# A change to a kernel

A Trainium2 kernel in raw Bass. Each change is traced through the code before it is run; then its result is given, and at the end why.

## The inputs

The reference program's inputs, by name, type and shape:

~~~text
x: float32 [128, 128, 256]
ctx_1024: float32 [128, 128, 256]
mask_1x1xSxS2_ik1: int32 [1, 1, 128, 128]
L0_attn_Wq: float32 [256, 256]
L0_attn_bq: float32 [256]
L0_attn_Wk: float32 [256, 256]
L0_attn_bk: float32 [256]
L0_attn_Wv: float32 [256, 256]
L0_attn_bv: float32 [256]
L0_attn_Wo: float32 [256, 256]
L0_attn_bo: float32 [256]
L0_xattn_wq_w: float32 [256, 256]
L0_xattn_wq_b: float32 [256]
L0_xattn_wk_w: float32 [256, 256]
L0_xattn_wk_b: float32 [256]
L0_xattn_wv_w: float32 [256, 256]
L0_xattn_wv_b: float32 [256]
L0_xattn_wo_w: float32 [256, 256]
L0_xattn_wo_b: float32 [256]
L0_ffn_W_fc: float32 [1024, 256]
L0_ffn_ln_w: float32 [1024]
L0_ffn_ln_b: float32 [1024]
L0_ffn_W_proj: float32 [256, 1024]
~~~

## The kernel

This version passes the check below. Parts that the changes do not touch are left out, as marked.

~~~python
from contextlib import ExitStack
import concourse.bass as bass
from concourse import mybir
F32, F16, BF16, I32 = mybir.dt.float32, mybir.dt.float16, mybir.dt.bfloat16, mybir.dt.int32
ALU = mybir.AluOpType
ACT = mybir.ActivationFunctionType
AX = mybir.AxisListType
P = 128
B, S, D = 128, 128, 256
H = 16
HD = D // H
F = 1024
G = 4
NG = B // G
T = G * S
KT = D // P
FT = F // P
PAIRS = H // 2
HALF = 64
STACK = 3 * HD
QUADS = H // 4
VW = 32
WS = 8.0
SHIFT = WS * WS
EXP_SCALE = 1.0 / (HD ** 0.5 * SHIFT)
LN_EPS = 1e-5
GAMMA_EPS = 1e-6
MASKED = 1e-9
NEG = -1e30
HI, LO = 0, 1
SPLITS = ((HI, HI), (LO, HI), (HI, LO))
SQ, SK, SV, SO, XQ, XK, XV, XO = range(8)
STACK_DMAS = 3 * FT
class Inputs:
    def __init__(self, x, ctx, mask, sWq, sbq, sWk, sbk, sWv, sbv, sWo, sbo,
                 xWq, xbq, xWk, xbk, xWv, xbv, xWo, xbo, Wfc, lnw, lnb, Wp):
        self.x, self.ctx, self.mask = x, ctx, mask
        self.weights = [sWq, sWk, sWv, sWo, xWq, xWk, xWv, xWo]
        self.qk_biases = [sbq, sbk, xbq, xbk]
        self.v_biases, self.o_biases = [sbv, xbv], [sbo, xbo]
        self.Wfc, self.lnw, self.lnb, self.Wp = Wfc, lnw, lnb, Wp
class Shared:
    def __init__(self, sb):
        self.WT = sb("WT", [P, 8, 2, KT, D], F16)
        self.wfcT = sb("wfcT", [P, KT, F], F16)
        self.wpT = sb("wpT", [P, FT, D], F16)
        self.bcol = sb("bcol", [P, 4, KT])
        self.boB = sb("boB", [P, 2, D])
        self.lnwB = sb("lnwB", [P, F])
        self.c2B = sb("c2B", [P, D])
        self.ident = sb("ident", [P, P])
        self.ident16 = sb("ident16", [P, P], F16)
        self.identb = sb("identb", [P, P], BF16)
        self.mhalf = sb("mhalf", [P, G])
        self.eps = sb("eps", [P, G])
        self.maskB4 = sb("maskB4", [P, 4, S], BF16)
        self.maskBT4 = sb("maskBT4", [P, G, S], BF16)
        self.maskcT = sb("maskcT", [P, S])
        self.cntW = sb("cntW", [P, 1])
        self.mfloor = sb("mfloor", [P, 1])
def allocators(nc, stack, program):
    sb = lambda name, shape, dt=F32: stack.enter_context(nc.sbuf_tensor(name, shape, dt))
    ps = lambda name, shape, dt=F32: stack.enter_context(nc.psum_tensor(name, shape, dt))
    sem = lambda name: program.enter_context(nc.semaphore(name))
    return sb, ps, sem
def wait(engine, sem, count):
    if not isinstance(count, int) or count > 0:
        engine.wait_ge(sem, count)
def decoder_layer_kernel(nc, ins, out):
    x2_dram = nc.dram_tensor("x2_scratch", (B, S, D), F32, kind="Internal").ap()
    with ExitStack() as stack:
        sb, _, _ = allocators(nc, stack, stack)
        sh = Shared(sb)
        setup(nc, stack, ins, sh)
        attention(nc, stack, ins, sh, x2_dram)
        ffn(nc, stack, sh, x2_dram, out)
def setup(nc, program, ins, sh):
    WT, wfcT, wpT, bcol, boB, lnwB, c2B = sh.WT, sh.wfcT, sh.wpT, sh.bcol, sh.boB, sh.lnwB, sh.c2B
    ident, ident16, identb, mhalf = sh.ident, sh.ident16, sh.identb, sh.mhalf
    maskB4, maskBT4, maskcT, cntW, mfloor = sh.maskB4, sh.maskBT4, sh.maskcT, sh.cntW, sh.mfloor
    with ExitStack() as stack:
        sb, ps, sem = allocators(nc, stack, program)
# ... lines 83 to 94 left out
        nthr = sb("nthr", [P, 2])
        imask = sb("imask", [P, S], I32)
        maskc = sb("maskc", [P, S])
        bank = ps("setup_bank", [P, 8, 512])
        w_in = sem("w_in")
        f_in, small_in, mask_in = sem("f_in"), sem("small_in"), sem("mask_in")
        zeroed, consts = sem("zeroed"), sem("consts")
        w_T, w_hi, w_lo = sem("w_T"), sem("w_hi"), sem("w_lo")
        abs_done, total_done, gamma_done, thr_done = sem("abs_done"), sem("total_done"), sem("gamma_done"), sem("thr_done")
        neg_done, tern_done, f_T, f_out = sem("neg_done"), sem("tern_done"), sem("f_T"), sem("f_out")
        lnb_done, c2_mm, c2_done = sem("lnb_done"), sem("c2_mm"), sem("c2_done")
        m_done, mc_done, m_T, m_out, cnt_done = sem("m_done"), sem("mc_done"), sem("m_T"), sem("m_out"), sem("cnt_done")
        scaled, bv_split, bo_mm, bo_done = sem("scaled"), sem("bv_split"), sem("bo_mm"), sem("bo_done")
        NSMALL = 4 + 2 + 2 + 1 + 1
        with nc.Block() as block:
            @block.sync
            def _(sp):
                for n, w in enumerate(ins.weights):
                    sp.dma_start(wnat[:, n], w.rearrange("(m p) i -> p m i", p=P)).then_inc(w_in, 16)
                for n, b in enumerate(ins.qk_biases):
                    sp.dma_start(bcol[:, n], b.rearrange("(m p) -> p m", p=P), allow_slow_non_contiguous=True).then_inc(small_in, 16)
                for n, b in enumerate(ins.v_biases):
                    sp.dma_start(bv_col[:, n * KT:(n + 1) * KT], b.rearrange("(m p) -> p m", p=P), allow_slow_non_contiguous=True).then_inc(small_in, 16)
                sp.dma_start(lnb_col[:, :], ins.lnb.rearrange("(t p) -> p t", p=P), allow_slow_non_contiguous=True).then_inc(small_in, 16)
            @block.scalar
            def _(act):
                act.dma_start(fnat[:, 0], ins.Wfc.rearrange("(t p) d -> p t d", p=P)).then_inc(f_in, 16)
                act.dma_start(fnat[:, 1], ins.Wp.rearrange("(t p) h -> p t h", p=P)).then_inc(f_in, 16)
                act.dma_start(imask[:, :], ins.mask[0, 0]).then_inc(mask_in, 16)
                for n in range(2):
                    act.dma_start(boB[:, n], ins.o_biases[n].partition_broadcast(P)).then_inc(small_in, 16)
                act.dma_start(lnwB[:, :], ins.lnw.partition_broadcast(P)).then_inc(small_in, 16)
                act.wait_ge(f_in, 32)
                for n in range(2):
                    if n:
                        act.wait_ge(abs_done, n)
                    nc.scalar.activation(junk[:, :], fnat[:, n], ACT.Abs, accum_out=asum[:, n:n + 1]).then_inc(abs_done, 1)
                for n in range(8):
                    act.wait_ge(w_T, n + 1)
                    nc.scalar.activation(WT[:, n, HI], bank[:, n, :].rearrange("p (k o) -> p k o", k=KT),
                                         ACT.Copy, scale=WS).then_inc(w_hi, 1)
            @block.gpsimd
            def _(pool):
                for t in (ident, ident16, identb):
                    nc.gpsimd.memset(t[:, :], 0.0).then_inc(zeroed, 1)
                nc.gpsimd.memset(ones[:, :], 1.0).then_inc(zeroed, 1)
                nc.gpsimd.memset(mhalf[:, :], -0.5).then_inc(zeroed, 1)
                nc.gpsimd.memset(sh.eps[:, :], LN_EPS).then_inc(zeroed, 1)
                pool.wait_ge(zeroed, 6)
                for t in (ident, ident16, identb):
                    nc.gpsimd.affine_select(out=t[:, :], in_=t[:, :], compare_op=ALU.not_equal, fill=1.0,
                                            base=0, pattern=[[-1, P]], channel_multiplier=1).then_inc(consts, 1)
            @block.vector
            def _(dve):
                dve.wait_ge(total_done, 1)
                nc.vector.tensor_scalar(thr[:, :], bank[:, 7, 0:2], 1.0 / (F * D), GAMMA_EPS, ALU.mult, ALU.add).then_inc(gamma_done, 1)
                dve.wait_ge(gamma_done, 1)
                nc.vector.tensor_scalar(nthr[:, :], thr[:, :], -0.5, None, ALU.mult).then_inc(thr_done, 1)
                dve.wait_ge(thr_done, 1)
                nc.vector.tensor_scalar(thr[:, :], thr[:, :], 0.5, None, ALU.mult).then_inc(thr_done, 1)
                dve.wait_ge(thr_done, 2)
                for n in range(2):
                    nc.vector.tensor_scalar(neg[:, n], fnat[:, n], nthr[:, n:n + 1], None, ALU.is_lt).then_inc(neg_done, 1)
                for n in range(2):
                    dve.wait_ge(neg_done, n + 1)
                    nc.vector.scalar_tensor_tensor(fnat[:, n], fnat[:, n], thr[:, n:n + 1], neg[:, n],
                                                   ALU.is_gt, ALU.subtract).then_inc(tern_done, 1)
                for n in range(8):
                    dve.wait_ge(w_hi, n + 1)
                    nc.vector.scalar_tensor_tensor(WT[:, n, LO].rearrange("p k o -> p (k o)"), bank[:, n, :], WS,
                                                   WT[:, n, HI].rearrange("p k o -> p (k o)"),
                                                   ALU.mult, ALU.subtract).then_inc(w_lo, 1)
                dve.wait_ge(small_in, 16 * NSMALL)
                nc.vector.tensor_scalar(bcol[:, :, :], bcol[:, :, :], WS, None, ALU.mult).then_inc(scaled, 1)
                for c in range(2 * KT):
                    last = nc.vector.tensor_copy(bvB[:, HI, c], bv_col[:, c:c + 1].broadcast_to([P, P]))
                last.then_inc(bv_split, 1)
                dve.wait_ge(bv_split, 1)
                for c in range(2 * KT):
                    last = nc.vector.tensor_tensor(bvB[:, LO, c], bv_col[:, c:c + 1].broadcast_to([P, P]), bvB[:, HI, c], ALU.subtract)
                last.then_inc(bv_split, 1)
                for t in range(FT):
                    last = nc.vector.tensor_copy(lnbB[:, t], lnb_col[:, t:t + 1].broadcast_to([P, P]))
                last.then_inc(lnb_done, 1)
                for kt in range(KT):
                    dve.wait_ge(f_T, kt + 1)
                    nc.vector.tensor_copy(wfcT[:, kt].rearrange("p (a h) -> p a h", a=2), bank[:, 2 * kt:2 * kt + 2, :]).then_inc(f_out, 1)
                dve.wait_ge(f_T, KT + 1)
                nc.vector.tensor_copy(wpT[:, :, :].rearrange("p (a t) d -> p a (t d)", a=4), bank[:, 4:8, :]).then_inc(f_out, 1)
                nc.vector.tensor_copy(wpT32[:, :, :].rearrange("p (a t) d -> p a (t d)", a=4), bank[:, 4:8, :]).then_inc(f_out, 1)
                dve.wait_ge(c2_mm, 1)
                nc.vector.tensor_copy(c2B[:, :], bank[:, 0, 0:D]).then_inc(c2_done, 1)
                dve.wait_ge(bo_mm, 1)
                nc.vector.scalar_tensor_tensor(boB[:, :, :].rearrange("p n d -> p (n d)"), bank[:, 2, :], 1.0 / WS,
                                               boB[:, :, :].rearrange("p n d -> p (n d)"), ALU.mult, ALU.add).then_inc(bo_done, 1)
                dve.wait_ge(mask_in, 16)
                nc.vector.tensor_copy(maskc[:, :], imask[:, :]).then_inc(m_done, 1)
                dve.wait_ge(m_done, 1)
                nc.vector.tensor_scalar(maskc[:, :], maskc[:, :], 0.0, None, ALU.is_equal).then_inc(mc_done, 1)
                dve.wait_ge(mc_done, 1)
                nc.vector.tensor_reduce(cntW[:, :], maskc[:, :], AX.X, ALU.add).then_inc(cnt_done, 1)
                for n in range(4):
                    nc.vector.tensor_scalar(maskB4[:, n], maskc[:, :], NEG, None, ALU.mult)
                dve.wait_ge(cnt_done, 1)
                nc.vector.tensor_scalar(mfloor[:, :], cntW[:, :], 0.0, NEG, ALU.is_le, ALU.mult).then_inc(cnt_done, 1)
                dve.wait_ge(cnt_done, 2)
                nc.vector.tensor_scalar(mfloor[:, :], mfloor[:, :], MASKED * HD ** 0.5 * SHIFT, None, ALU.add).then_inc(cnt_done, 1)
                nc.vector.tensor_scalar(cntW[:, :], cntW[:, :], WS, None, ALU.mult).then_inc(cnt_done, 1)
                dve.wait_ge(m_T, 1)
                nc.vector.tensor_copy(maskcT[:, :], bank[:, 1, 0:S]).then_inc(m_out, 1)
                for n in range(G):
                    nc.vector.tensor_scalar(maskBT4[:, n], bank[:, 1, 0:S], NEG, None, ALU.mult).then_inc(m_out, 1)
            @block.tensor
            def _(pe):
                pe.wait_ge(consts, 3)
                pe.wait_ge(abs_done, 2)
                nc.tensor.matmul(bank[:, 7, 0:2], ones[:, :], asum[:, :], start=True, stop=True).then_inc(total_done, 1)
                pe.wait_ge(gamma_done, 1)
                pe.wait_ge(w_in, 16 * 8)
                for n in range(8):
                    for mt in range(KT):
                        for kt in range(KT):
                            last = nc.tensor.transpose(bank[:, n, kt * D + mt * P:kt * D + (mt + 1) * P],
                                                       wnat[:, n, mt, kt * P:(kt + 1) * P], ident[:, :])
                    last.then_inc(w_T, 1)
                pe.wait_ge(w_lo, 8)
                pe.wait_ge(tern_done, 2)
                fc = fnat[:, 0].rearrange("p (t d) -> p t d", t=FT)
                pj = fnat[:, 1].rearrange("p (t h) -> p t h", t=KT)
                for kt in range(KT):
                    for t in range(FT):
                        last = nc.tensor.transpose(bank[:, 2 * kt + t // 4, (t % 4) * P:(t % 4 + 1) * P],
                                                   fc[:, t, kt * P:(kt + 1) * P], ident[:, :])
                    last.then_inc(f_T, 1)
                for t in range(FT):
                    for m in range(KT):
                        o = (t % 2) * D + m * P
                        last = nc.tensor.transpose(bank[:, 4 + t // 2, o:o + P], pj[:, m, t * P:(t + 1) * P], ident[:, :])
                last.then_inc(f_T, 1)
                pe.wait_ge(f_out, 4)
                pe.wait_ge(lnb_done, 1)
                for t in range(FT):
                    last = nc.tensor.matmul(bank[:, 0, 0:D], lnbB[:, t], wpT32[:, t], start=(t == 0), stop=(t == FT - 1))
                last.then_inc(c2_mm, 1)
                pe.wait_ge(bv_split, 2)
                for n, wo in enumerate((SO, XO)):
                    for m, (a, wp) in enumerate(SPLITS):
                        for kt in range(KT):
                            last = nc.tensor.matmul(bank[:, 2, n * D:(n + 1) * D], bvB[:, a, n * KT + kt], WT[:, wo, wp, kt],
                                                    start=(m == 0 and kt == 0), stop=(m == 2 and kt == KT - 1))
                last.then_inc(bo_mm, 1)
                pe.wait_ge(mc_done, 1)
                nc.tensor.transpose(bank[:, 1, 0:S], maskc[:, :], ident[:, :]).then_inc(m_T, 1)
class Chain:
    def __init__(self, name, sb, ps, sem, first_weight, prob):
        n = name
        self.cross = name == "cross"
# ... lines 252 to 265 left out
        self.stk = sb(n + "_stk", [P, 2, FT // 2, KT, T], F16)
        self.vals = sb(n + "_vals", [P, G, H, VW])
        self.prob = prob
# ... lines 269 to 271 left out
        self.negmT = sb(n + "_negmT", [H, T], F16)
        self.rec = sb(n + "_rec", [P, QUADS, G * 4])
        self.att = sb(n + "_att", [P, G, D])
        self.asp = sb(n + "_asp", [P, 2, G, D], F16)
        self.ahl = sb(n + "_ahl", [P, 2, KT, T], F16)
        self.bk = ps(n + "_bk", [P, 4, 512])
# ... lines 278 to 297 left out
        self.negm_ready = sem(n + "_negm_ready")
        self.mT_ready = sem(n + "_mT_ready")
        self.mT_out = sem(n + "_mT_out")
        self.m_in = sem(n + "_m_in")
        self.st_mm = sem(n + "_st_mm")
        self.exp_done = sem(n + "_exp_done")
        self.pv_done = sem(n + "_pv_done")
# ... lines 305 to 317 left out
def attention(nc, program, ins, sh, x2_dram):
# ... lines 319 to 321 left out
    with ExitStack() as stack:
        sb, ps, sem = allocators(nc, stack, program)
        prob = sb("prob", [P, 2, 4, T])
        slf = Chain("self", sb, ps, sem, 0, prob)
        crs = Chain("cross", sb, ps, sem, 4, prob)
# ... lines 327 to 338 left out
        u_mm, ue_ready, stored = sem("u_mm"), sem("ue_ready"), sem("stored")
        def present(g):
            return g if not isinstance(g, int) or 0 <= g < NG else None
        def step(slot, i):
            slot(crs, slf, present(i - 1), present(i), present(i + 1), present(i))
            slot(slf, crs, present(i + 1), present(i - 1), present(i), present(i + 2))
        def steps(engine, slot):
            for i in range(-2, 2):
                step(slot, i)
            with engine.Fori(2, NG - 2) as i:
                step(slot, i)
            for i in range(NG - 2, NG + 1):
                step(slot, i)
        def out_bank(ch, qd):
            return ch.bk[:, 2, :] if qd == QUADS - 1 else (slf if ch.cross else crs).bk[:, 2 + qd % 2, :]
        def turned_bank(ch, qd):
            return ch.bk[:, 1, :] if qd == QUADS - 1 else (slf if ch.cross else crs).bk[:, (0, 1, 3)[qd], :]
        def stack_rows(sp, ch, g, block, heads):
            parts, done, count = ((slice(1, 3), ch.qk_hi, 4), (slice(0, 3, 2), ch.qk_lo, 2), (slice(1, 4, 2), ch.qk_lo, 4))[block]
            if not heads:
                return
            sp.wait_ge(done, 4 * g + count)
            for j in heads:
                rows, to = slice(HD * j, HD * j + HD), HALF * (j % 2) + HD * block
                sp.dma_start(ch.stk[to:to + HD, :, j // 2], ch.qk[rows, parts]).then_inc(ch.stacked, 16)
        EARLY = {slf: 3, crs: 4}
        def sp_slot(sp, y, x, att, tail, proj, norm):
            if x.cross and proj is not None and present(proj + 1) is not None:
                ctx_group = ctx_groups[proj + 1]
                sp.wait_ge(cs_lo, proj + 1)
                sp.dma_start(cin[:, :, :], ctx_group).then_inc(c_loaded, 16)
            early = EARLY[x]
            if proj is not None:
                stack_rows(sp, x, proj, 0, range(early))
            if att is not None:
                sp.wait_ge(y.mT_out, att + 1)
                for r in range(2):
                    sp.dma_start(y.stk[HALF * r + STACK:HALF * (r + 1), 0].rearrange("p a k t -> p (a k) t"),
                                 y.negmT[:, :].unsqueeze(1).broadcast_to([H, PAIRS, T])).then_inc(y.m_in, 16)
            if proj is not None:
                stack_rows(sp, x, proj, 0, range(early, FT))
                stack_rows(sp, x, proj, 1, range(FT))
                stack_rows(sp, x, proj, 2, range(FT))
                if not x.cross and present(proj + 1) is not None:
                    x_group = x_groups[proj + 1]
                    sp.wait_ge(slf.xb_ready, proj + 1)
                    sp.dma_start(slf.src[:, :, :], x_group).then_inc(slf.loaded, 16)
            if x.cross and tail is not None:
                x2_group = x2_groups[tail]
                sp.wait_ge(crs.y_ready, tail + 1)
                sp.dma_start(x2_group, crs.att[:, :, :]).then_inc(stored, 16)
        FIRST, LAST = slice(0, D - 4 * HD), slice(D - 4 * HD, D)
        def pool_slot(pool, y, x, att, tail, proj, norm):
            def deviations():
                if norm is not None:
                    pool.wait_ge(y.var_ready, norm + 1)
                    wait(pool, y.xn_ready, norm)
                    nc.gpsimd.tensor_tensor(y.rstd[:, :], y.ve[:, :], sh.mhalf[:, :], ALU.pow).then_inc(y.rstd_ready, 1)
            def lo(src, split, hi_ready, lo_ready, count, cols=slice(0, D)):
                pool.wait_ge(hi_ready, count)
                nc.gpsimd.tensor_tensor(split[:, LO, :, cols], src[:, :, cols], split[:, HI, :, cols],
                                        ALU.subtract).then_inc(lo_ready, 1)
# ... lines 401 to 406 left out
            if tail is not None:
                pool.wait_ge(x.xb_ready, tail + 1)
                if not x.cross:
                    wait(pool, crs.xb_ready, tail)
                pool.wait_ge(x.op_out, tail + 1)
                y_out = crs.att if x.cross else crs.src
# ... lines 413 to 425 left out
        def qk_bank(ch, n):
            return ch.bk[:, ch.pb + n % 2, :]
        def act_qk(act, ch, g, n):
            act.wait_ge(ch.qk_mm, 4 * g + n + 1)
            if n == 0:
                wait(act, ch.stacked, 16 * STACK_DMAS * g)
            act.activation(ch.qk[:, 1 + n // 2, n % 2], qk_bank(ch, n), ACT.Identity,
                           bias=sh.bcol[:, 2 * ch.which + n // 2, n % 2:n % 2 + 1]).then_inc(ch.qk_hi, 1)
        def act_slot(y, x, att, tail, proj, norm):
            act = nc.scalar
            def both(turned, hl, bank, ready, g):
                if g is not None:
                    act.wait_ge(turned, g + 1)
                    act.activation(hl[:, :].rearrange("p a k t -> p a (k t)"), x.bk[:, bank:bank + 2, :].bitcast(F16),
                                   ACT.Copy).then_inc(ready, 1)
            def split_context():
                if norm is not None:
                    act.wait_ge(c_loaded, 16 * norm + 16)
                    act.activation(cs[:, HI], cin[:, :, :], ACT.Copy).then_inc(cs_hi, 1)
            def split_norm():
                if norm is not None:
                    act.wait_ge(y.xn_ready, norm + 1)
                    act.activation(y.xs[:, HI], y.xn[:, :, :], ACT.Copy).then_inc(y.xs_hi, 1)
            def split_outputs(ch, g, quads, cols):
                if g is not None:
                    act.wait_ge(ch.ao_ready, 4 * g + quads)
                    act.activation(ch.asp[:, HI, :, cols], ch.att[:, :, cols], ACT.Copy).then_inc(ch.as_hi, 1)
            def tiles(*some):
                if proj is not None:
                    for n in some:
                        act_qk(act, x, proj, n)
            def values_out():
                if proj is not None:
                    for n in range(2):
                        act.wait_ge(x.v_mm, 2 * proj + n + 1)
                        act.activation(x.vals[:, 2 * n:2 * n + 2, :, 0:HD].rearrange("p b h d -> p (b h) d"),
                                       x.bk[:, x.pb + n, :].rearrange("p (a d) -> p a d", d=HD), ACT.Copy).then_inc(x.v_ready, 1)
            def products_out():
                if tail is not None:
                    act.wait_ge(x.op_mm, tail + 1)
                    act.activation(x.att[:, :, :].rearrange("p b d -> p (b d)"), x.bk[:, x.tb:x.tb + 2, :].rearrange("p a d -> p (a d)"),
                                   ACT.Copy, scale=1.0 / WS).then_inc(x.op_out, 1)
            if x.cross:
                both(x.xT_ready, x.xhl, x.pb, x.xhl_ready, proj)
# ... lines 470 to 479 left out
            if att is not None:
                if y.cross:
                    act.wait_ge(earg_ready, att + 1)
                    act.activation(ew[:, :, :].rearrange("p b h -> p (b h)"), earg[:, :], ACT.Exp, scale=HD ** -0.5).then_inc(ew_ready, 1)
                act.wait_ge(y.mT_ready, att + 1)
                wait(act, y.m_in, 32 * att)
                act.activation(y.negmT[:, :], y.bk[0:H, 0, 0:T // 2].bitcast(F16), ACT.Copy).then_inc(y.mT_out, 1)
            if x.cross:
                values_out()
                if att is None:
                    products_out()
            else:
                products_out()
                values_out()
            if att is not None:
                for n in range(H):
                    qd = n // 4
                    if n == 4 and x.cross:
                        products_out()
                    if n == 8 and y.cross:
                        split_context()
                    if n == (12 if y.cross else 8):
                        split_norm()
                    if n % 4 == 0 and qd > 1:
                        act.wait_ge(y.pv_done, 4 * att + qd - 1)
                    act.wait_ge(y.st_mm, 16 * att + n + 1)
                    act.activation(y.prob[:, qd % 2, n % 4], y.bk[:, n % 4, :], ACT.Exp, scale=EXP_SCALE).then_inc(y.exp_done, 1)
                act.wait_ge(y.pv_done, 4 * att + QUADS)
                act.wait_ge(y.o_out, 4 * att + QUADS - 1)
                act.activation(y.oT[:, QUADS - 1], out_bank(y, QUADS - 1), ACT.Copy).then_inc(y.o_out, 1)
# ... lines 510 to 514 left out
        def dve_qk(dve, ch, g, n):
            dve.wait_ge(ch.qk_hi, 4 * g + n + 1)
            dve.scalar_tensor_tensor(ch.qk[:, 3 * (n // 2), n % 2], qk_bank(ch, n),
                                     sh.bcol[:, 2 * ch.which + n // 2, n % 2:n % 2 + 1],
                                     ch.qk[:, 1 + n // 2, n % 2], ALU.add, ALU.subtract).then_inc(ch.qk_lo, 1)
        def dve_max(dve, ch, g, m):
            dve.wait_ge(ch.s_mm, 8 * g + m + 1)
            o = 2 * (m % 2)
            dve.tensor_reduce(ch.mx[:, 8 * m:8 * m + 8].rearrange("p (j r) -> p r j", r=2),
                              ch.bk[:, o:o + 2, :].rearrange("p r (j k) -> p r j k", j=4), AX.X, ALU.max).then_inc(ch.max_done, 1)
        def dve_normalise(dve, ch, g, qd):
            dve.wait_ge(ch.oT_ready, 4 * g + qd + 1)
            o = turned_bank(ch, qd).rearrange("p (b h c) -> p b h c", b=G, h=4)[:, :, :, 0:HD + 1]
            if qd == 0:
                if ch.cross:
                    wait(dve, stored, 16 * g)
                else:
                    wait(dve, ch.y_ready, g)
            if ch.cross:
                if qd == 0:
                    dve.wait_ge(ue_ready, 2 * g + 2)
                    dve.wait_ge(ecnt_ready, g + 1)
                dve.tensor_tensor(total[:, qd], o, ue[:, :, 4 * qd:4 * qd + 4, :], ALU.add).then_inc(ch.den_ready, 1)
# ... lines 538 to 545 left out
        def dve_slot(y, x, att, tail, proj, norm):
            dve = nc.vector
            def maxima(*eights):
                if att is not None:
                    for m in eights:
                        dve_max(dve, y, att, m)
            def tiles(*some):
                if proj is not None:
                    for n in some:
                        dve_qk(dve, x, proj, n)
# ... lines 556 to 608 left out
            if att is not None:
# ... lines 610 to 614 left out
                dve_normalise(dve, y, att, QUADS - 2)
        def tile_product(ch, bank, w, tile, moving):
            for n, (a, wp) in enumerate(SPLITS):
                for kt in range(KT):
                    last = nc.tensor.matmul(ch.bk[:, bank, :], sh.WT[:, w, wp, kt, tile * P:(tile + 1) * P], moving[:, a, kt, :],
                                            start=(n == 0 and kt == 0), stop=(n == 2 and kt == KT - 1))
            return last
        def token_product(ch, bank, w, b, tokens):
            for n, (a, wp) in enumerate(SPLITS):
                for kt in range(KT):
                    last = nc.tensor.matmul(ch.bk[:, bank, (b % 2) * D:(b % 2 + 1) * D], tokens[:, a, kt, b * S:(b + 1) * S],
                                            sh.WT[:, w, wp, kt, :], start=(n == 0 and kt == 0), stop=(n == 2 and kt == KT - 1))
            return last
        def turn_split(ch, bank, split):
            for part in (HI, LO):
                out = ch.bk[:, bank + part, :].bitcast(F16)
                for kt in range(KT):
                    for b in range(G):
                        at = kt * T + b * S
                        last = nc.tensor.transpose(out[:, at:at + S], split[:, part, b, kt * P:(kt + 1) * P], sh.ident16[:, :])
            return last
        def pe_scores(pe, ch, g, m):
            b, eight = divmod(m, 2)
            if m == 0:
                pe.wait_ge(ch.stacked, 16 * STACK_DMAS * (g + 1))
                pe.wait_ge(ch.v_ready, 2 * g + 2)
                wait(pe, ch.op_out, g)
            if m > 1:
                pe.wait_ge(ch.max_done, 8 * g + m - 1)
            if ch.cross:
                for r in range(2):
                    pe.matmul(ch.bk[:, 2 * (m % 2) + r, :], sh.identb[:, :], sh.maskB4[:, :, :], start=True, stop=False, skip_group_check=True)
            for j in range(4):
                for r in range(2):
                    rows = slice(HALF * r, HALF * r + STACK)
                    last = pe.matmul(ch.bk[:, 2 * (m % 2) + r, j * S:(j + 1) * S], ch.stk[rows, 0, j, eight, b * S:(b + 1) * S],
                                     ch.stk[rows, 1, j, eight, b * S:(b + 1) * S], start=not ch.cross, stop=True, skip_group_check=True)
            last.then_inc(ch.s_mm, 1)
        def pe_shifted(pe, ch, g, n):
            if n == 0:
                pe.wait_ge(ch.m_in, 32 * (g + 1))
            if n in (2, 3) and ch.cross:
                pe.wait_ge(ue_ready, 2 * g + n - 1)
            if n > 3:
                pe.wait_ge(ch.exp_done, 16 * g + n - 3)
            if ch.cross:
                pe.matmul(ch.bk[:, n % 4, :], sh.identb[:, :], sh.maskBT4[:, :, :], start=True, stop=False, skip_group_check=True)
            rows = slice(HALF * (n % 2), HALF * (n % 2 + 1))
            for b in range(G):
                last = pe.matmul(ch.bk[:, n % 4, b * S:(b + 1) * S], ch.stk[rows, 1, n // 2 % 4, n // 8, b * S:(b + 1) * S],
                                 ch.stk[rows, 0, n // 2 % 4, n // 8, b * S:(b + 1) * S], start=not ch.cross, stop=True, skip_group_check=True)
            last.then_inc(ch.st_mm, 1)
        def pe_values(pe, ch, g, qd):
            pe.wait_ge(ch.exp_done, 16 * g + 4 * qd + 4)
            if qd == 2:
                pe.wait_ge(ch.o_out, 4 * g + 1)
            for b in range(G):
                for jq in range(4):
                    last = pe.matmul(out_bank(ch, qd)[32 * jq:32 * jq + VW, b * S:(b + 1) * S], ch.vals[:, b, 4 * qd + jq, :],
                                     ch.prob[:, qd % 2, jq, b * S:(b + 1) * S], start=True, stop=True, skip_group_check=True)
            last.then_inc(ch.pv_done, 1)
        def pe_turn_outputs(pe, ch, g, qd):
            pe.wait_ge(ch.o_out, 4 * g + qd + 1)
            for b in range(G):
                last = pe.transpose(turned_bank(ch, qd)[:, b * S:(b + 1) * S], ch.oT[:, qd, b * S:(b + 1) * S], sh.ident[:, :])
            last.then_inc(ch.oT_ready, 1)
        def pe_slot(y, x, att, tail, proj, norm):
            pe = nc.tensor
            other = chl if x.cross else x.xhl
            def scores(*eights):
                if att is not None:
                    for m in eights:
                        if m == 1 and tail is not None:
                            pe.wait_ge(x.ao_ready, 4 * tail + 3)
                        pe_scores(pe, y, att, m)
            def tiles(*some):
                if proj is not None:
                    for n in some:
                        if n > 1:
                            pe.wait_ge(x.qk_lo, 4 * proj + n - 1)
                        tile_product(x, x.pb + n % 2, (x.wq, x.wk)[n // 2], n % 2, other if n > 1 else x.xhl).then_inc(x.qk_mm, 1)
            def values():
                if proj is not None:
                    for b in range(G):
                        if b % 2 == 0:
                            pe.wait_ge(x.qk_lo, 4 * proj + 3 + b // 2)
                        last = token_product(x, x.pb + b // 2, x.wv, b, other)
                        if b % 2:
                            last.then_inc(x.v_mm, 1)
            def products(*batches):
                if tail is not None:
                    if 0 in batches:
                        pe.wait_ge(x.ahl_ready, tail + 1)
                    for b in batches:
                        last = token_product(x, x.tb + b // 2, x.wo, b, x.ahl)
                        if b == G - 1:
                            last.then_inc(x.op_mm, 1)
            def turn_input():
                pe.wait_ge(x.xs_lo, proj + 1)
                turn_split(x, x.pb, x.xs).then_inc(x.xT_ready, 1)
            def turn_att():
                if tail is not None:
                    pe.wait_ge(x.as_lo, 2 * tail + 2)
                    turn_split(x, x.tb, x.asp).then_inc(x.aT_ready, 1)
            def turn_maxima():
                if att is not None:
                    pe.wait_ge(y.negm_ready, att + 1)
                    for b in range(G):
                        last = pe.transpose(y.bk[0:H, 0, b * S // 2:(b + 1) * S // 2].bitcast(F16), y.negm[:, b * H:(b + 1) * H], sh.ident16[:, :])
                    last.then_inc(y.mT_ready, 1)
# ... lines 725 to 783 left out
                        last.then_inc(u_mm, 1)
            if att is not None:
                for qd in range(QUADS):
                    for n in range(4 * qd, 4 * qd + 4):
                        pe_shifted(pe, y, att, n)
                        if n == 3 and x.cross:
                            products(3)
                    if qd == 1:
                        if proj is not None:
# ... lines 793 to 803 left out
        with nc.Block() as block:
            @block.sync
            def _(sp):
                sp.dma_start(slf.src[:, :, :], x_groups[0]).then_inc(slf.loaded, 16)
                sp.dma_start(cin[:, :, :], ctx_groups[0]).then_inc(c_loaded, 16)
                sp.wait_ge(primed, 8)
                steps(sp, lambda *a: sp_slot(sp, *a))
                sp.wait_ge(stored, 16 * NG)
            @block.gpsimd
            def _(pool):
                for ch in (slf, crs):
                    nc.gpsimd.memset(ch.vals[:, :, :, :], 0.0).then_inc(primed, 1)
                    nc.gpsimd.memset(ch.stk[:, 1], 0.0).then_inc(primed, 1)
                for r in range(2):
                    pool.wait_ge(primed, 4 + 2 * r)
                    for ch in (slf, crs):
                        nc.gpsimd.affine_select(out=ch.stk[:, 1], in_=ch.stk[:, 1], compare_op=ALU.not_equal, fill=SHIFT,
                                                base=-(HALF * r + STACK + r), pattern=[[-2, FT // 2], [-FT, KT], [0, T]],
                                                channel_multiplier=1).then_inc(primed, 1)
                for ch in (slf, crs):
                    nc.gpsimd.memset(ch.vals[:, :, :, HD:HD + 1], WS).then_inc(primed, 1)
                steps(pool, lambda *a: pool_slot(pool, *a))
            @block.scalar
            def _(act):
                act.wait_ge(primed, 10)
                steps(act, act_slot)
            @block.vector
            def _(dve):
                steps(dve, dve_slot)
            @block.tensor
            def _(pe):
                steps(pe, pe_slot)
def ffn(nc, program, sh, x2_dram, out):
    x2_groups = x2_dram.rearrange("(n b) s d -> n s b d", b=G)
    out_groups = out.rearrange("(n b) s d -> n s b d", b=G)
    BODY = 2 * G
    HF = F // 2
    with ExitStack() as stack:
        sb, ps, sem = allocators(nc, stack, program)
# ... lines 843 to 875 left out
        def here(k):
            return not isinstance(k, int) or 0 <= k < B
        def steps(engine, body):
            for i in (-1, 0):
                body(i)
            with engine.Fori(1, B // BODY - 2) as i:
                body(i)
            for i in range(B // BODY - 2, B // BODY + 1):
                body(i)
        def sp_body(sp, i):
            for half in range(2):
                s = 2 * i + half
                if here(4 * s - 4):
                    out_group = out_groups[s - 1]
                    sp.wait_ge(y_ready, 4 * s)
                    sp.dma_start(out_group, y[:, 1 - half]).then_inc(stored[1 - half], 16)
                if here(4 * s) and here(4 * s + 8):
                    x2_group = x2_groups[s + 2]
                    sp.wait_ge(xc_ready, s + 1)
                    sp.dma_start(src[:, half], x2_group).then_inc(loaded[half], 16)
# ... lines 896 to 1026 left out
            def _(sp):
                for n in range(2):
                    sp.dma_start(src[:, n], x2_groups[n]).then_inc(loaded[n], 16)
                steps(sp, lambda i: sp_body(sp, i))
                for n in range(2):
                    sp.wait_ge(stored[n], 16 * (NG // 2))
            @block.gpsimd
            def _(pool):
                steps(pool, pool_body)
            @block.scalar
            def _(act):
                steps(act, act_body)
            @block.vector
            def _(dve):
                steps(dve, dve_body)
            @block.tensor
            def _(pe):
                steps(pe, pe_body)
INPUTS = ("x", "ctx_1024", "mask_1x1xSxS2_ik1",
# ... lines 1046 to 1048 left out
def kernel(**inputs):
# ... lines 1050 to 1054 left out
    for name in INPUTS:
        a = np.ascontiguousarray(inputs[name])
        arrays["in_" + name] = a
        aps.append(nc.dram_tensor("in_" + name, a.shape, mybir.dt.from_np(a.dtype), kind="ExternalInput").ap())
    out = nc.dram_tensor("out_0", (B, S, D), F32, kind="ExternalOutput").ap()
# ... lines 1060 to 1063 left out
~~~

## The check

Each version is built for the chip and then run in the instruction-level simulator with its race detector on. The run must end, and the outputs must be finite and agree with the reference within bounds. A version can fail by a data race, a semaphore race, a deadlock, NaN or inf, wrong values, a read of memory that it has not written, or a refusal by the build. The simulator fills memory that was never written with NaN and refuses most reads of bytes that still belong to an earlier tile. The race detector takes semaphore waits and drains, with what follows from them, as order. Queue order serves between TensorE's matmuls and transposes, except in the row-tile case below; on another engine it does not order a compute instruction's write after an earlier compute instruction's read, whatever the distance. It also counts as data races, when nothing orders them, two engines on one PSUM bank and 32-partition quadrant, reads included; two matmuls from different row tiles of one tiling mode into one bank and quadrant; and two Pool instructions in which different Q7 cores both read or both write the same 16 partitions, the cores being counted from each operand's start partition. A wait on an engine's compute instruction covers its earlier compute instructions. Most reads of SBUF or PSUM bytes last written under another tensor's name are refused, padding included.

## Change 1, to the kernel above

~~~diff
--- before.py
+++ after.py
@@ -298,7 +298,7 @@
         self.negm_ready = sem(n + "_negm_ready")
         self.mT_ready = sem(n + "_mT_ready")
         self.mT_out = sem(n + "_mT_out")
-        self.m_in = sem(n + "_m_in")
+        self.m_in = [sem(n + "_m_in_first"), sem(n + "_m_in_last")]
         self.st_mm = sem(n + "_st_mm")
         self.exp_done = sem(n + "_exp_done")
         self.pv_done = sem(n + "_pv_done")
@@ -361,22 +361,13 @@
             for j in heads:
                 rows, to = slice(HD * j, HD * j + HD), HALF * (j % 2) + HD * block
                 sp.dma_start(ch.stk[to:to + HD, :, j // 2], ch.qk[rows, parts]).then_inc(ch.stacked, 16)
-        EARLY = {slf: 3, crs: 4}
         def sp_slot(sp, y, x, att, tail, proj, norm):
             if x.cross and proj is not None and present(proj + 1) is not None:
                 ctx_group = ctx_groups[proj + 1]
                 sp.wait_ge(cs_lo, proj + 1)
                 sp.dma_start(cin[:, :, :], ctx_group).then_inc(c_loaded, 16)
-            early = EARLY[x]
             if proj is not None:
-                stack_rows(sp, x, proj, 0, range(early))
-            if att is not None:
-                sp.wait_ge(y.mT_out, att + 1)
-                for r in range(2):
-                    sp.dma_start(y.stk[HALF * r + STACK:HALF * (r + 1), 0].rearrange("p a k t -> p (a k) t"),
-                                 y.negmT[:, :].unsqueeze(1).broadcast_to([H, PAIRS, T])).then_inc(y.m_in, 16)
-            if proj is not None:
-                stack_rows(sp, x, proj, 0, range(early, FT))
+                stack_rows(sp, x, proj, 0, range(FT))
                 stack_rows(sp, x, proj, 1, range(FT))
                 stack_rows(sp, x, proj, 2, range(FT))
                 if not x.cross and present(proj + 1) is not None:
@@ -482,8 +473,14 @@
                     act.wait_ge(earg_ready, att + 1)
                     act.activation(ew[:, :, :].rearrange("p b h -> p (b h)"), earg[:, :], ACT.Exp, scale=HD ** -0.5).then_inc(ew_ready, 1)
                 act.wait_ge(y.mT_ready, att + 1)
-                wait(act, y.m_in, 32 * att)
+                for kt in range(KT):
+                    wait(act, y.m_in[kt], 32 * att)
                 act.activation(y.negmT[:, :], y.bk[0:H, 0, 0:T // 2].bitcast(F16), ACT.Copy).then_inc(y.mT_out, 1)
+                act.wait_ge(y.mT_out, att + 1)
+                for kt in range(KT):
+                    for r in range(2):
+                        act.dma_start(y.stk[HALF * r + STACK:HALF * (r + 1), 0, :, kt],
+                                      y.negmT[:, :].unsqueeze(1).broadcast_to([H, FT // 2, T])).then_inc(y.m_in[kt], 16)
             if x.cross:
                 values_out()
                 if att is None:
@@ -492,18 +489,18 @@
                 products_out()
                 values_out()
             if att is not None:
-                for n in range(H):
-                    qd = n // 4
-                    if n == 4 and x.cross:
+                for p in range(PAIRS):
+                    qd, two = p // 2, 2 * (p % 2)
+                    if p == 2 and x.cross:
                         products_out()
-                    if n == 8 and y.cross:
+                    if p == 4 and y.cross:
                         split_context()
-                    if n == (12 if y.cross else 8):
+                    if p == (6 if y.cross else 4):
                         split_norm()
-                    if n % 4 == 0 and qd > 1:
+                    if p % 2 == 0 and qd > 1:
                         act.wait_ge(y.pv_done, 4 * att + qd - 1)
-                    act.wait_ge(y.st_mm, 16 * att + n + 1)
-                    act.activation(y.prob[:, qd % 2, n % 4], y.bk[:, n % 4, :], ACT.Exp, scale=EXP_SCALE).then_inc(y.exp_done, 1)
+                    act.wait_ge(y.st_mm, 8 * att + p + 1)
+                    act.activation(y.prob[:, qd % 2, two:two + 2], y.bk[:, two:two + 2, :], ACT.Exp, scale=EXP_SCALE).then_inc(y.exp_done, 1)
                 act.wait_ge(y.pv_done, 4 * att + QUADS)
                 act.wait_ge(y.o_out, 4 * att + QUADS - 1)
                 act.activation(y.oT[:, QUADS - 1], out_bank(y, QUADS - 1), ACT.Copy).then_inc(y.o_out, 1)
@@ -633,6 +630,12 @@
                         at = kt * T + b * S
                         last = nc.tensor.transpose(out[:, at:at + S], split[:, part, b, kt * P:(kt + 1) * P], sh.ident16[:, :])
             return last
+        def add_mask(pe, ch, bank, mask):
+            for turn in range(2):
+                for r in range(2):
+                    rows = slice(HALF * r, HALF * (r + 1))
+                    pe.matmul(ch.bk[:, bank + (r + turn) % 2, :], sh.identb[rows, :], mask[rows, :, :],
+                              start=(turn == 0), stop=False, skip_group_check=True)
         def pe_scores(pe, ch, g, m):
             b, eight = divmod(m, 2)
             if m == 0:
@@ -642,30 +645,31 @@
             if m > 1:
                 pe.wait_ge(ch.max_done, 8 * g + m - 1)
             if ch.cross:
-                for r in range(2):
-                    pe.matmul(ch.bk[:, 2 * (m % 2) + r, :], sh.identb[:, :], sh.maskB4[:, :, :], start=True, stop=False, skip_group_check=True)
+                add_mask(pe, ch, 2 * (m % 2), sh.maskB4)
             for j in range(4):
                 for r in range(2):
                     rows = slice(HALF * r, HALF * r + STACK)
                     last = pe.matmul(ch.bk[:, 2 * (m % 2) + r, j * S:(j + 1) * S], ch.stk[rows, 0, j, eight, b * S:(b + 1) * S],
                                      ch.stk[rows, 1, j, eight, b * S:(b + 1) * S], start=not ch.cross, stop=True, skip_group_check=True)
             last.then_inc(ch.s_mm, 1)
-        def pe_shifted(pe, ch, g, n):
-            if n == 0:
-                pe.wait_ge(ch.m_in, 32 * (g + 1))
-            if n in (2, 3) and ch.cross:
-                pe.wait_ge(ue_ready, 2 * g + n - 1)
-            if n > 3:
-                pe.wait_ge(ch.exp_done, 16 * g + n - 3)
+        def pe_shifted(pe, ch, g, p):
+            bank = 2 * (p % 2)
+            if p % 4 == 0:
+                pe.wait_ge(ch.m_in[p // 4], 32 * (g + 1))
+            if p == 1 and ch.cross:
+                pe.wait_ge(ue_ready, 2 * g + 2)
+            if p > 1:
+                pe.wait_ge(ch.exp_done, 8 * g + p - 1)
             if ch.cross:
-                pe.matmul(ch.bk[:, n % 4, :], sh.identb[:, :], sh.maskBT4[:, :, :], start=True, stop=False, skip_group_check=True)
-            rows = slice(HALF * (n % 2), HALF * (n % 2 + 1))
+                add_mask(pe, ch, bank, sh.maskBT4)
             for b in range(G):
-                last = pe.matmul(ch.bk[:, n % 4, b * S:(b + 1) * S], ch.stk[rows, 1, n // 2 % 4, n // 8, b * S:(b + 1) * S],
-                                 ch.stk[rows, 0, n // 2 % 4, n // 8, b * S:(b + 1) * S], start=not ch.cross, stop=True, skip_group_check=True)
+                for r in range(2):
+                    rows = slice(HALF * r, HALF * (r + 1))
+                    last = pe.matmul(ch.bk[:, bank + r, b * S:(b + 1) * S], ch.stk[rows, 1, p % 4, p // 4, b * S:(b + 1) * S],
+                                     ch.stk[rows, 0, p % 4, p // 4, b * S:(b + 1) * S], start=not ch.cross, stop=True, skip_group_check=True)
             last.then_inc(ch.st_mm, 1)
         def pe_values(pe, ch, g, qd):
-            pe.wait_ge(ch.exp_done, 16 * g + 4 * qd + 4)
+            pe.wait_ge(ch.exp_done, 8 * g + 2 * qd + 2)
             if qd == 2:
                 pe.wait_ge(ch.o_out, 4 * g + 1)
             for b in range(G):
@@ -784,9 +788,9 @@
                         last.then_inc(u_mm, 1)
             if att is not None:
                 for qd in range(QUADS):
-                    for n in range(4 * qd, 4 * qd + 4):
-                        pe_shifted(pe, y, att, n)
-                        if n == 3 and x.cross:
+                    for p in range(2 * qd, 2 * qd + 2):
+                        pe_shifted(pe, y, att, p)
+                        if p == 1 and x.cross:
                             products(3)
                     if qd == 1:
                         if proj is not None:
~~~

### Trace

1. The hunks in order:
- Chain: `m_in` becomes a list of two semaphores per chain.
- `sp_slot`: `EARLY`, the SP wait on `y.mT_out` and both shift-row DMAs go. `stack_rows` block 0 runs whole.
- `act_slot`, before the values: two waits on `m_in[kt]`, then the `negmT` copy, a wait on `mT_out`, and four DMAs from the Activation queue into `stk[48:64 / 112:128, 0, :, kt]`.
- `act_slot`, exps: 8 pairs instead of 16 tiles, two banks read per ACTIVATE. `st_mm` and `exp_done` count 8 per group.
- `add_mask` is new: four K=64 matmuls onto two banks.
- `pe_scores` uses `add_mask` on banks 0/1 or 2/3.
- `pe_shifted` is indexed by pair p, with banks 2*(p%2) and +1.
- `pe_values` waits on `8g+2qd+2`.
- `pe_slot` loops over pairs, with `products(3)` after p=1.

2. Shapes of the moved DMAs. `stk` is `[P, 2, FT//2, KT, T]` = [128,2,4,2,512]. `y.stk[48:64, 0, :, kt]` is [16,4,512], and the source `unsqueeze(1).broadcast_to([H, FT // 2, T])` is [16,4,512]. The partition sits in dim 0 on both sides. For kt=0 and 1 with r=0 and 1, all eight (a,k) blocks of rows 48..63 and 112..127 are written, as the removed pair of DMAs did. No element is named twice, and f16 to f16 needs no cast, which HWDGE could not do.

3. Does the DMA see a finished `negmT`? The copy increments `mT_out`, and `act.wait_ge(y.mT_out, att + 1)` stands before the DMAs. It closes. Reuse of `negmT`: for att=1 the waits are `m_in[0] >= 32` and `m_in[1] >= 32`. Each semaphore receives 2x16 per group, so each full count means both of its DMAs landed. The next group's increments come only after these waits, so the two in flight never mix with an earlier group.

4. Can these DMAs overwrite rows that the previous group's `pe_shifted` still reads? Activation waited on `st_mm >= 8*(att-1)+8` at p=7 of that group, and the increment is on the last matmul of the pair. PE matmuls complete in order, so all those reads are over. `pe_scores` reads only rows to +48 of each half and does not touch these rows.

5. The removed SP wait: what else did `y.mT_out` protect? The remaining `stack_rows` calls write rows 0..47 of `x.stk` behind `sp.wait_ge(done, 4*g+count)`. Each of those follows an Activation or DVE instruction that waited for `qk_mm`, which PE issues after x's earlier score matmuls. The x load and the x2 store wait on `xb_ready` and `y_ready`. None rested on `mT_out`. SP also loses a dependency, so no new cycle starts there.

6. Counts of the pair loop, g=0: p=0 waits `m_in[0] >= 32`; p=1 has no exp wait; p=2 waits `exp_done >= 1`, which is the exp of p=0, the last reader of banks 0/1. p=3 waits for 2; p=4 waits `m_in[1] >= 32` and `exp_done >= 3`; p=7 waits for 6, the exp of p=5. For g=1, p=0 has no exp wait, but `m_in[0] >= 64` follows `mT_out`, which follows the score phase. `pe_values` qd=0 waits for 2 and qd=3 for 8: right. Activation waits `st_mm >= 8*att+p+1`, one increment per pair. `prob` slot qd%2 is rewritten at p=4 after `pv_done >= 1` and at p=6 after 2, which are qd 0 and 1. The figures agree.

7. The `ue_ready` wait moved: formerly n=2 waited for 2g+1 and n=3 for 2g+2. Now p=1 waits for 2g+2 before either of banks 2 and 3 is written. `products(3)` came after n=3 and now comes after p=1, so nothing formerly before the wait has moved behind it, apart from the n=2 matmuls. The producers of `ue_ready` are partly in left-out lines. No printed line makes them need the n=2 tile, since `exp_done` consumers in print start at n>3.

8. Exp operands: out `prob[:, s, two:two+2]` is [128,2,512], in `bk[:, two:two+2, :]` is [128,2,512] fp32, 1024 elements per partition against ScalarE's 4K for PSUM. Legal. Are both banks finished by PE? The increment is on the last matmul, r=1 of b=3, and matmuls complete in program order, so it covers the r=0 one.

9. Pair matmuls in `pe_shifted`: for each b, r=0 uses rows 0..63 into bank+0, r=1 uses rows 64..127 into bank+1. Each bank has one row tile here, so among themselves these do not clash. In self, the score matmuls keep the same pairing.

10. `add_mask` values: turn 0, r=0 multiplies `identb[0:64, :]` by `mask[0:64]`, which gives mask rows in outputs 0..63 and zeros in 64..127, with start=True. Turn 1 brings the other half, start=False, into the same bank. The sum equals the old K=128 product. The numbers are right if the four land in order.

11. `add_mask` placement, base 0, written out:
- turn 0, r=0: row tile 0, bank 0.
- turn 0, r=1: row tile 64, bank 1.
- turn 1, r=0: row tile 0, bank (0+1)%2 = 1.
- turn 1, r=1: row tile 64, bank (1+1)%2 = 0.

Is anything between the second and the third? They are neighbours on PE, from row tiles 64 and 0, both in the 64-row mode. Both write bank 1, all 128 output partitions, so all four quadrants. No semaphore wait stands between them. The Trainium skill's PSUM page says that two TensorE writes from different row tiles of one mode into one bank and quadrant collide, and that software must synchronise them; TensorE queue order is not accepted across row tiles by the check. The first and fourth are the same case on bank 0.

12. Do later matmuls add more? In `pe_scores` for cross, j=0, r=0 uses row tile 0 into bank 0 just after turn 1, r=1 wrote bank 0 from row tile 64. No wait lies between them either. The old mask product used K=128 over the full array, a different tiling mode, and therefore did not meet this rule. `pe_shifted` with `maskBT4` repeats the pattern.

13. When is it reached? `step` calls `slot(slot's y = crs, x = slf, present(i - 1), ...)`. At i=1, att=0 for cross, and `pe_scores(pe, crs, 0, 0)` issues `add_mask`. This happens before the loop over middle groups, on every schedule. The self chain's attention at att=0 comes earlier and has no mask, so it passes by steps 3 to 9.

14. Weighing: hidden lines of `pe_slot`, `dve_slot` and `__init__` could hold other users of the changed counters, but no printed line shows a stale one. Operands look legal for the build, and two more semaphores are a small growth. The fault of step 11 is certain wherever cross attention runs. It should be reported as a PSUM conflict between row tiles, before any wrong value is compared. The forecast is a data race.

Verdict before the run: it fails with a data race (chance of passing: 5 in 100).

### Result

The version failed with a data race.

~~~text
PsumBankConflict: PSUM bank conflict (core 0): PE WRITE(cross_bk) and the earlier PE WRITE(cross_bk) both use PSUM bank 5, partitions 0-31, and nothing orders them: the earlier instruction is PE instruction #756 and engine PE is only synchronized with PE instructions through #734. PSUM collision: two Tensor Engine matmuls from different row tiles (stationary operands at SBUF partitions 64 and 0, tiling mode 64x128) write the same PSUM bank quadrant (partitions 0-127 and 0-127) without ordering. The PE array runs different row tiles of one tiling mode concurrently; on trn2 this is NRT error 1004 (PSUM_COLLISION) at 4 or more fp32 columns per matmul and silently wrong sums at 1-2 columns.
Prior Instruction I-3151 :  PE Matmult out=[dt.float32@cross_bk_set+512:[[2048, 128], [1, 512]]] in=[dt.bfloat16@maskB4_set+32768:[[512, 64], [1, 512]], dt.bfloat16@identb_set+8192:[[128, 64], [1, 128]]] start_tensor_calc=True stop_tensor_calc=False tile_size=(64, 128) tile_position=(64, 0) 
Current Instruction I-3152 :  PE Matmult out=[dt.float32@cross_bk_set+512:[[2048, 128], [1, 512]]] in=[dt.bfloat16@maskB4_set:[[512, 64], [1, 512]], dt.bfloat16@identb_set:[[128, 64], [1, 128]]] start_tensor_calc=False stop_tensor_calc=False tile_size=(64, 128) tile_position=(0, 0) 
~~~

## Trying a fix

Step 11 found it: in `add_mask`, I-3151 (turn 0, r=1, tile 64) and I-3152 (turn 1, r=0, tile 0) both write `cross_bk` offset 512, bank 5. Each bank's mask needs one K=128 product, which also removes step 12's clash and mends `maskBT4`.

~~~diff
--- before.py
+++ after.py
@@ -632,9 +632,7 @@
             return last
         def add_mask(pe, ch, bank, mask):
-            for turn in range(2):
-                for r in range(2):
-                    rows = slice(HALF * r, HALF * (r + 1))
-                    pe.matmul(ch.bk[:, bank + (r + turn) % 2, :], sh.identb[rows, :], mask[rows, :, :],
-                              start=(turn == 0), stop=False, skip_group_check=True)
+            for r in range(2):
+                pe.matmul(ch.bk[:, bank + r, :], sh.identb[:, :], mask[:, :, :],
+                          start=True, stop=False, skip_group_check=True)
         def pe_scores(pe, ch, g, m):
             b, eight = divmod(m, 2)
~~~

Every 64-row product into a bank then comes from that bank's own row tile, and the mask product uses the full array, as in the passing kernel. Both banks still get their mask before the pair. At quad boundaries the halved `exp_done` counts cover the same tiles as before. The risk left is a left-out user of the old counts or of `ue_ready`, or an ordering that rested on the removed SP wait; none is visible in print. Chance of passing: 85 in 100.

The patched version passed the check.

The pass confirms the cause and the one edit to `add_mask` in the simulator; the patched version was not run on a chip. The patch cures the fault, adds no wait, and gives up the 64-row split of the mask. "Each bank's mask needs one K=128 product" is too strong: two 64-row products from the bank's own row tile would also do, with both mask halves and the matching halves of `identb` placed on that tile's partitions, and so would a wait between the two row tiles' writes.

## Why change 1 failed

The message gives the rule, and the Trainium skill's PSUM page agrees: different row tiles of one tiling mode may not write one bank and quadrant unordered, and queue order does not serve there. The passing kernel's mask product contracts all 128 rows of `identb`, so it had no second row tile.

A chip would be harmed too: the page measured error 1004 at 4 or more columns, and here there are 512.

The trace in hindsight. The forecast was right, and step 11 decided it. Step 13 rightly places the first cross scores at i=1 with att=0. Step 5 says each copy follows "an Activation or DVE instruction that waited for `qk_mm`". `dve_qk` waits on `qk_hi`, and only the Activation instruction before it waits on `qk_mm`, so the order holds by one more link. The same step names rows 0..47 alone; for odd `j` the copies go to rows 64..111. Step 7 calls the producers of `ue_ready` partly left out; no printed line increments it, so the step rests on left-out lines for all of them. The patched version keeps the pair loop, the moved DMAs and the split `m_in`, and its pass settles the doubts of steps 3 to 8 for the simulator. The further pair of step 12 was never reached by the message, and the patch removes it as well.

To carry over. When matmuls use row tiles, list for every PSUM bank and quadrant which row tiles write it, including earlier and later matmuls that only the queue orders. Two different row tiles of one mode on one bank and quadrant need an order beyond the TensorE queue.
